# A change to a kernel

A Trainium2 kernel in raw Bass. Each change is traced through the code before it is run; then its result is given, and at the end why.

## The inputs

From the reference program:

~~~python
kernel_name = 'mk_flamingo_gated_d1_seqx_r4_baa6c3'
~~~

The reference program's inputs, by name, type and shape:

~~~text
x: float32 [64, 128, 256]
ctx_1024: float32 [64, 128, 256]
mask_BxS2_bf0: bool [64, 128]
g_xattn: float32 [1]
g_ffn: float32 [1]
L0_xattn_Wq: float32 [256, 1024]
L0_xattn_Wk: float32 [256, 1024]
L0_xattn_Wv: float32 [256, 1024]
L0_xattn_Wo: float32 [1024, 256]
L0_xattn_bo: float32 [256]
L0_ffn_w_gate: float32 [768, 256]
L0_ffn_w_up: float32 [768, 256]
L0_ffn_w_down: float32 [256, 768]
~~~

## The kernel

This version passes the check below. Parts that the changes do not touch are left out, as marked.

~~~python
from contextlib import ExitStack
import concourse.bass as bass
from concourse import mybir
ALU = mybir.AluOpType
ACT = mybir.ActivationFunctionType
F32 = mybir.dt.float32
F32R = mybir.dt.float32r
I16 = mybir.dt.int16
U16 = mybir.dt.uint16
U8 = mybir.dt.uint8
X = mybir.AxisListType.X
P = 128
NB = 4
HD = 64
SCALE = HD ** -0.5
FMAX = 3.4028234663852886e38
EPS = 1e-5
QMAX = 32767.0
# ... lines 19 to 24 stand in the diff
    if not isinstance(n, int) or n > 0:
        eng.wait_ge(s, n)
def attention(nc, x, ctx, mask, g_xattn, wq, wk, wv, wo, bo, w_ffn, ident, ones, x1_d, xn2_d, w_raw, amax_x):
    B, S, D = x.shape
    INNER = wq.shape[1]
    assert S == P and D == 2 * P and INNER % P == 0 and B % NB == 0
    KC = D // P
    NC = INNER // P
    G = B // NB
    U = G * NC
    T = NB * P
# ... lines 36 to 60 left out
    with ExitStack() as st:
        def sb(name, shape, dt=F32):
            return st.enter_context(nc.sbuf_tensor(name, shape, dt))
        def sem(name):
            return st.enter_context(nc.semaphore(name))
# ... lines 66 to 110 left out
        x_loaded = sem("x_loaded")
# ... lines 112 to 174 left out
        block = st.enter_context(nc.Block())
# ... lines 176 to 179 left out
            def load_x(g):
                sp.dma_start(x_in[:], x[bass.ds(g * NB, NB)].rearrange("b p d -> p b d")).then_inc(x_loaded, 16)
# ... lines 182 to 269 left out
            def high(g, i, n):
                b, before = nth(g, i)
                act.wait_ge(projected[b], before + 1)
                nc.scalar.activation(t_hi[n // KC][:, n % KC, :], proj[b][:], ACT.Copy).then_inc(high_done, 1)
# ... lines 274 to 355 left out
            def low(g, i, n, high_before):
                b, before = nth(g, i)
                dve.wait_ge(high_done, high_before + 1)
                nc.vector.tensor_tensor(t_lo[n // KC][:, n % KC, :], proj[b][:], t_hi[n // KC][:, n % KC, :].bitcast(F32),
                                        ALU.subtract).then_inc(copied[b], 1)
# ... lines 361 to 487 left out
            def product(b, before, stat, mov, n=KC):
                wait(pe, copied[b], before)
                passes = [(k, s, m) for k in range(n) for s, m in split(0, 1)]
                for j, (k, s, m) in enumerate(passes):
                    last = nc.tensor.matmul(proj[b][:], stat(s, k), mov(m, k), start=(j == 0), stop=(j == len(passes) - 1))
                last.then_inc(projected[b], 1)
# ... lines 494 to 598 left out
def two_buffers(eng, G, step):
    step(0, 0, False)
    step(1, 1, False)
    with eng.Fori(1, G // 2 - 1) as i:
        step(2 * i, 0, False)
# ... lines 604 to 617 stand in the diff
        last = nc.tensor.matmul(bank, stat(s, k), mov(m, k), start=(j == 0), stop=(j == len(passes) - 1))
    return last
def gate_products(nc, w_raw, ident, ones, xn2_d, n_x_d, gate_d, wup, wd, n_x, xT, stage, amax_x, ext_gate, s_x, G):
    I, KC = wup[0].shape[2], wup[0].shape[1]
    D = KC * P
    IC, T = I // P, NB * P
    RING = IC
    W1 = IC * D
    with ExitStack() as st:
        def sb(name, shape, dt=F32):
            return st.enter_context(nc.sbuf_tensor(name, shape, dt))
        def sem(name):
            return st.enter_context(nc.semaphore(name))
        wgate = [sb(f"wgate_{n}", [P, KC, I], F32R) for n in ("hi", "lo")]
        xin = sb("xin", [P, 2, NB, D])
# ... lines 633 to 638 stand in the diff
        w_high = sem("w_high2")
        w_copied = sem("w_copied")
        amax_local = sem("amax_local")
        amax_row = sem("amax_row")
        amax_top = sem("amax_top")
        amax_all = sem("amax_all")
        scale_step = sem("scale_step")
# ... lines 646 to 652 stand in the diff
        reduced = sem("reduced")
        n_x_stored = [sem(f"n_x_stored{b}") for b in range(2)]
        stored = [sem(f"gate_stored{b}") for b in range(2)]
        block = st.enter_context(nc.Block())
        HI = IC // 2
        targets = (wup, wgate)
        w_jobs = [("ug", m, k, h) for m in (1, 0) for k in range(KC) for h in range(2)] + [("d", i, 0, 0) for i in range(HI)]
        def weights(n, part):
            kind, m, k, h = w_jobs[n]
            if kind == "ug":
                return targets[m][part][:, k, h * HI * P:(h + 1) * HI * P], ring[n % RING][:, 0:HI * P]
            return wd[part][:, 2 * m * D:(2 * m + 2) * D], ring[n % RING][:]
        @block.sync
        def _(sp):
            def load(t, b):
                sp.dma_start(xin[:, b], xn2_d[:, t]).then_inc(x_loaded[b], 16)
            def step(t, b, more):
                if more:
# ... lines 671 to 677 stand in the diff
                sp.wait_ge(staged, IC * (t + 1))
                sp.dma_start(gate_d[:, t], stage[b][:]).then_inc(stored[b], 16)
            load(0, 0)
            load(1, 1)
            with sp.Fori(0, G // 2 - 1) as i:
# ... lines 683 to 686 left out
            for b in range(2):
                sp.wait_ge(stored[b], 8 * G - 16 * b)
                sp.wait_ge(n_x_stored[b], 8 * G)
        @block.scalar
        def _(act):
            for n in range(len(w_jobs)):
# ... lines 693 to 719 stand in the diff
            v = nc.vector
            v.tensor_reduce(a1[:], amax_x[:], X, ALU.max).then_inc(amax_local, 1)
            dve.wait_ge(amax_row, 1)
            v.tensor_reduce(a2[:], tr[0][0:1, 0:P], X, ALU.max).then_inc(amax_top, 1)
            dve.wait_ge(amax_all, 1)
            v.tensor_scalar(s_x[:], tr[1][:, 0:1], 1.0 / QMAX, TINY, ALU.mult, ALU.max).then_inc(scale_step, 1)
            dve.wait_ge(scale_step, 1)
            v.reciprocal(inv_x[:], s_x[:]).then_inc(scale_step, 1)
            dve.wait_ge(scale_step, 2)
            for n in range(len(w_jobs)):
# ... lines 730 to 740 stand in the diff
                    v.tensor_reduce(ext_gate[:, e, bass.ds(2 * t + h, 1)], stage[b][:, h * HI * T:(h + 1) * HI * T],
# ... lines 742 to 751 stand in the diff
            for n, (kind, m, k, h) in enumerate(w_jobs):
                if n == 1:
                    pe.wait_ge(amax_local, 1)
                    nc.tensor.transpose(tr[0][0:1, 0:P], a1[:], ident[:]).then_inc(amax_row, 1)
                if n == 3:
                    pe.wait_ge(amax_top, 1)
                    nc.tensor.matmul(tr[1][:, 0:1], ones[0:1, :], a2[:], start=True, stop=True).then_inc(amax_all, 1)
                if n >= RING:
                    pe.wait_ge(w_copied, n - RING + 1)
                for e in range(HI if kind == "ug" else 4):
                    if kind == "ug":
                        at = m * W1 + (h * HI + e) * D + k * P
                    else:
                        at = 2 * W1 + (e % 2) * I + (2 * m + e // 2) * P
                    last = nc.tensor.transpose(ring[n % RING][:, e * P:(e + 1) * P], w_raw[:, at:at + P], ident[:])
                last.then_inc(w_transposed, 1)
            def transpose_x(t, b):
                pe.wait_ge(x_loaded[b], 8 * (t - b) + 16)
                for k in range(KC):
                    wait(pe, x_int, KC * (t - 1) + k + 1)
                    for e in range(NB):
                        last = nc.tensor.transpose(tr[k][:, e * P:(e + 1) * P], xin[:, b, e, k * P:(k + 1) * P], ident[:])
                    last.then_inc(x_transposed, 1)
# ... lines 775 to 781 stand in the diff
                            lambda m, k: xT[b][m][:, k, :], KC).then_inc(product_done, 1)
            pe.wait_ge(scale_step, 1)
            transpose_x(0, 0)
            pe.wait_ge(w_copied, len(w_jobs))
            two_buffers(pe, G, step)
NEGATIVE_SILU = 0.279
def gate_scales(nc, ident, ones, gate_d, last_gate, ext_gate, s_x, s_g, k_g, k_p, s_p, G, N):
    with ExitStack() as st:
        def sb(name, shape, dt=F32):
            return st.enter_context(nc.sbuf_tensor(name, shape, dt))
        def sem(name):
            return st.enter_context(nc.semaphore(name))
        a1 = sb("a1g", [P, 2])
        a2 = sb("a2g", [P, 2])
# ... lines 796 to 799 left out
        a3 = sb("a3g", [P, 1])
# ... lines 801 to 820 left out
            def _(pe):
                pe.wait_ge(local, 2)
                nc.tensor.transpose(rows[0:2, :], a1[:], ident[:]).then_inc(row_done, 1)
                pe.wait_ge(spread_done, 1)
                nc.tensor.matmul(cols[:], ones[:], spread[:], start=True, stop=True).then_inc(overall, 1)
            @block.scalar
            def _(act):
                act.wait_ge(step_done, 8)
                nc.scalar.activation(sig_top[:], n_top[:], ACT.Sigmoid, scale=s_g[:, 0:1]).then_inc(top_sig, 1)
# ... lines 830 to 857 left out
        with ExitStack() as st2:
# ... lines 859 to 873 left out
            def _(sp):
                sp.wait_ge(slow_known, 1)
                with if_slow(sp):
                    with sp.Fori(0, G - 1) as t:
                        sp.wait_ge(prod_done, t + 1)
                        sp.dma_start(gate[:], gate_d[:, t]).then_inc(loaded, 16)
                    sp.wait_ge(prod_done, G)
                    sp.dma_start(gate[:], last_gate[:]).then_inc(loaded, 16)
            @block.tensor
            def _(pe):
                pe.wait_ge(slow_known, 1)
                with if_slow(pe):
                    pe.wait_ge(am_local, 1)
                    nc.tensor.transpose(rows[0:1, :], am1[:], ident[:]).then_inc(am_row, 1)
                    pe.wait_ge(am_topped, 1)
                    nc.tensor.matmul(cols[:, 0:1], ones[0:1, :], am_top[:], start=True, stop=True).then_inc(am_all, 1)
            @block.scalar
            def _(act):
                act.wait_ge(slow_known, 1)
                with if_slow(act):
                    with act.Fori(0, G) as t:
                        act.wait_ge(loaded, 16 * t + 16)
                        nc.scalar.activation(n_g[:], gate[:], ACT.Copy, scale=k_g[:, 0:1]).then_inc(rounded, 1)
                        act.wait_ge(rounded, t + 1)
                        nc.scalar.activation(sig[:], n_g[:], ACT.Sigmoid, scale=s_g[:, 0:1]).then_inc(sig_done, 1)
            @block.vector
            def _(dve):
                v = nc.vector
                dve.wait_ge(slow_known, 1)
                with if_slow(dve):
# ... lines 904 to 916 left out
                    v.tensor_copy(p_top[:], cols[:, 0:1]).then_inc(reduced, 1)
                    dve.wait_ge(reduced, G + 1)
# ... lines 919 to 922 left out
                    dve.wait_ge(step_done, n[0])
                chain(v.tensor_scalar(a3[:], p_top[:], unit_p[:, 0:1], 1.0 / QMAX, ALU.mult, ALU.mult))
                chain(v.tensor_scalar(s_p[:], a3[:], TINY, None, ALU.max))
# ... lines 926 to 1017 stand in the diff
                nc.scalar.activation(n_g[:, h], gate[:, h], ACT.Copy, scale=k_g[:, 0:1]).then_inc(rounded[h], 1)
            def sigmoid(t, h):
# ... lines 1020 to 1043 stand in the diff
            def silu(t, h):
                dve.wait_ge(sig_done[h], t + 1)
                wait(dve, silu_int[h], t)
                v.tensor_scalar(n_s[:, h], sig[:, h], 65536.0, 65535.0, ALU.mult, ALU.min).then_inc(sig_int[h], 1)
# ... lines 1048 to 1171 stand in the diff
            v.reciprocal(r_u[:], s_u[:]).then_inc(scale_step, 1)
# ... lines 1173 to 1211 stand in the diff
    n_u_loaded = [st.enter_context(nc.semaphore(f"n_u_loaded{b}")) for b in range(2)]
    x1_loaded = [st.enter_context(nc.semaphore(f"x1_loaded{b}")) for b in range(2)]
    def load(sp, t, b):
        sp.dma_start(n_u[b], n_u_d[:, t]).then_inc(n_u_loaded[b], 16)
    def load_x1(sp, t, b):
        sp.dma_start(x1[b], x1_d[:, group(t, G)]).then_inc(x1_loaded[b], 16)
    return n_u, x1, n_u_loaded, x1_loaded, load, load_x1
def down_products(nc, loads, g_ffn, ident, ones, n_h, res, n_p, wd, out, amax_hid, s_hid, G, IC):
    D = wd[0].shape[1] // IC
    KC, T = D // P, NB * P
    HJ = IC // 2
    H = HJ * T
    n_u, x1, n_u_loaded, x1_loaded, load, load_x1 = loads
    with ExitStack() as st:
        def sb(name, shape, dt=F32):
            return st.enter_context(nc.sbuf_tensor(name, shape, dt))
        def sem(name):
            return st.enter_context(nc.semaphore(name))
# ... lines 1230 to 1232 left out
        a1 = sb("a1o", [P, 1])
        a2 = sb("a2o", [1, 1])
        a3 = sb("a3o", [P, 1])
# ... lines 1236 to 1240 left out
        row = st.enter_context(nc.psum_tensor("row5", [1, P], F32))
        col = st.enter_context(nc.psum_tensor("col5", [P, 1], F32))
# ... lines 1243 to 1245 left out
        amax_row = sem("amax_row5")
        amax_top = sem("amax_top5")
        amax_all = sem("amax_all5")
        scale_step = sem("scale_step5")
        rounded = sem("rounded5")
# ... lines 1251 to 1254 left out
        stored = [sem(f"out_stored{b}") for b in range(2)]
        block = st.enter_context(nc.Block())
# ... lines 1257 to 1262 left out
            def step(t, b, more):
                if more:
                    sp.wait_ge(rounded, 2 * (t + 1))
                    load(sp, t + 2, b)
                if not (isinstance(t, int) and t == 0):
                    store(t - 1, 1 - b)
                    if not (isinstance(t, int) and t == G - 1):
                        load_x1(sp, t + 1, 1 - b)
# ... lines 1271 to 1284 left out
            def high(t, h):
                act.wait_ge(rounded, 2 * t + h + 1)
                wait(act, half_done, 2 * (t - 1) + h + 1)
                nc.scalar.activation(h_hi[:, h], n_h[:, h], ACT.Copy).then_inc(high_done, 1)
            def step(t, b, last):
                high(t, 1)
                if not last:
                    high(t + 1, 0)
# ... lines 1293 to 1315 left out
            def low(t, h):
                dve.wait_ge(high_done, 2 * t + h + 1)
                v.tensor_tensor(h_lo[:, h], n_h[:, h], h_hi[:, h].bitcast(F32), ALU.subtract).then_inc(low_done, 1)
# ... lines 1319 to 1345 left out
        def _(pe):
            def half(t, b, h):
# ... lines 1348 to 1351 left out
                for e in range(NB):
                    for j in range(HJ):
                        for n, (m, w) in enumerate(split(0, 1)):
                            at = (h * HJ + j) * D
# ... lines 1356 to 1359 left out
            def step(t, b, last):
                half(t, b, 0)
                half(t, b, 1)
            pe.wait_ge(amax_local, 1)
            nc.tensor.transpose(row[:], a1[:], ident[:]).then_inc(amax_row, 1)
            pe.wait_ge(amax_top, 1)
            nc.tensor.matmul(col[:], ones[0:1, :], a2[:], start=True, stop=True).then_inc(amax_all, 1)
            two_buffers(pe, G, step)
def program(nc, x, ctx, mask, g_xattn, g_ffn, wq, wk, wv, wo, bo, w_gate, w_up, w_down, out):
    B, S, D = x.shape
    I = w_up.shape[0]
    G, IC, KC, T = B // NB, I // P, D // P, NB * P
    N = IC * T
    assert G % 2 == 0 and G >= 8
    def dram(name, shape, dt=F32):
# ... lines 1375 to 1383 stand in the diff
        amax_x = sb("amax_x", [P, G])
        amax_hid = sb("amax_hid", [P, PAIRS * G])
        ext_gate = sb("ext_gate", [P, 2, 2 * G])
        amax_up = ext_gate[:].rearrange("p e n -> p (e n)")[:, 0:PAIRS * G]
        s_x, s_g, k_g, s_p, k_p, s_hid = (sb(n, [P, 1]) for n in ("s_x", "s_g", "k_g", "s_p", "k_p", "s_hid"))
        ident = sb("ident", [P, P])
        ones = sb("ones", [2, P])
        wd = [sb(f"wd_{n}", [P, IC * D], F32R) for n in ("hi", "lo")]
        w_raw = sb("w_raw", [P, 3 * IC * D])
        attention(nc, x, ctx, mask, g_xattn, wq, wk, wv, wo, bo, (w_up, w_gate, w_down), ident, ones, x1_d, xn2_d, w_raw, amax_x)
        gate = sb("gate", [P, N])
        stage = [sb(f"stage{b}", [P, N]) for b in range(2)]
        with ExitStack() as st1:
# ... lines 1397 to 1411 stand in the diff
            x1 = [a[:, half:half + NB * D].rearrange("p (b d) -> p b d", d=D) for a in stage]
            loads = down_loads(nc, st, n_u_d, x1_d, n_u_last, x1, G)
            def prefetch(sp):
# ... lines 1415 to 1422 stand in the diff
        down_products(nc, loads, g_ffn, ident, ones, n_h, res, n_p, wd, out, amax_hid, s_hid, G, IC)
INPUTS = ["x", "ctx_1024", "mask_BxS2_bf0", "g_xattn", "g_ffn", "L0_xattn_Wq", "L0_xattn_Wk", "L0_xattn_Wv", "L0_xattn_Wo",
          "L0_xattn_bo", "L0_ffn_w_gate", "L0_ffn_w_up", "L0_ffn_w_down"]
def kernel(**inputs):
# ... lines 1427 to 1439 left out
~~~

## The check

Each version is built for the chip and then run in the instruction-level simulator with its race detector on. The run must end, and the outputs must be finite and agree with the reference within bounds. A version can fail by a data race, a semaphore race, a deadlock, NaN or inf, wrong values, a read of memory that it has not written, or a refusal by the build. The simulator fills memory that was never written with NaN and refuses most reads of bytes that still belong to an earlier tile.

## Change 1, to the kernel above

~~~diff
--- before.py
+++ after.py
@@ -19,6 +19,7 @@
 TINY = 1e-12
 WBLOCK = 32
 WQMAX = 7.0
+LOW = 16
 def split(hi, lo):
     return [(hi, hi), (lo, hi), (hi, lo)]
 def wait(eng, s, n):
@@ -604,14 +605,6 @@
         step(2 * i + 1, 1, False)
     step(G - 2, 0, False)
     step(G - 1, 1, True)
-def skip_two(eng, G, step):
-    step(2, 0, False)
-    step(3, 1, False)
-    with eng.Fori(2, G // 2 - 1) as i:
-        step(2 * i, 0, False)
-        step(2 * i + 1, 1, False)
-    step(G - 2, 0, False)
-    step(G - 1, 1, True)
 def product(nc, bank, stat, mov, KC):
     passes = [(k, s, m) for k in range(KC) for s, m in split(0, 1)]
     for j, (k, s, m) in enumerate(passes):
@@ -633,6 +626,7 @@
         a1 = sb("a1", [P, 1])
         a2 = sb("a2", [1, 1])
         inv_x = sb("inv_x", [P, 1])
+        n_full = sb("n_full", [P, KC, T], I16)
         ring = [st.enter_context(nc.psum_tensor(f"ring{n}", [P, T], F32)) for n in range(RING)]
         tr = [st.enter_context(nc.psum_tensor(f"tr{k}", [P, T], F32)) for k in range(KC)]
         w_transposed = sem("w_transposed")
@@ -646,7 +640,7 @@
         x_loaded = [sem(f"xn2_loaded{b}") for b in range(2)]
         x_transposed = sem("x_transposed")
         x_int = sem("x_int")
-        x_high = sem("x_high")
+        x_split = sem("x_split")
         x_ready = sem("x_ready")
         product_done = sem("product_done")
         staged = sem("staged")
@@ -671,7 +665,7 @@
                     sp.wait_ge(x_transposed, KC * (t + 1))
                     load(t + 2, b)
                 last = isinstance(t, int) and t == G - 1
-                sp.wait_ge(x_int, KC * (t + 1))
+                sp.wait_ge(x_split, 2 * (t + 1))
                 sp.dma_start(n_x_d[:, 0] if last else n_x_d[:, 1:][:, t], n_x[:, b]).then_inc(n_x_stored[b], 16)
                 if last:
                     return
@@ -693,27 +687,30 @@
                 act.wait_ge(w_transposed, n + 1)
                 to, bank = weights(n, 0)
                 nc.scalar.activation(to, bank, ACT.Copy).then_inc(w_high, 1)
-            def quantise_x(t, b):
-                wait(act, n_x_stored[b], 8 * (t - b))
-                wait(act, x_ready, KC * (t - 1))
+            def quantise_x(t):
+                wait(act, x_split, 2 * t)
                 for k in range(KC):
                     act.wait_ge(x_transposed, KC * t + k + 1)
-                    nc.scalar.activation(n_x[:, b, k, :], tr[k][:], ACT.Copy, scale=inv_x[:, 0:1]).then_inc(x_int, 1)
+                    nc.scalar.activation(n_full[:, k, :], tr[k][:], ACT.Copy, scale=inv_x[:, 0:1]).then_inc(x_int, 1)
+            def widen_x(t, b, part):
                 wait(act, product_done, IC * (t - 1))
-                for k in range(KC):
-                    act.wait_ge(x_int, KC * t + k + 1)
-                    nc.scalar.activation(xT[b][0][:, k, :], n_x[:, b, k, :], ACT.Copy).then_inc(x_high, 1)
+                act.wait_ge(x_split, 2 * t + part + 1)
+                nc.scalar.activation(xT[b][part][:], n_x[:, b, part], ACT.Copy).then_inc(x_ready, 1)
             def step(t, b, last):
                 if not last:
-                    quantise_x(t + 1, 1 - b)
+                    quantise_x(t + 1)
                 for n in range(IC):
                     act.wait_ge(product_done, IC * t + n + 1)
                     if n == 0:
                         wait(act, reduced, 4 * (t - 1))
                         wait(act, stored[b], 8 * (t - b))
                     nc.scalar.activation(stage[b][:, n * T:(n + 1) * T], ring[n][:], ACT.Copy).then_inc(staged, 1)
+                    if not last and 1 <= n <= 2:
+                        widen_x(t + 1, 1 - b, n - 1)
             act.wait_ge(scale_step, 2)
-            quantise_x(0, 0)
+            quantise_x(0)
+            widen_x(0, 0, 0)
+            widen_x(0, 0, 1)
             two_buffers(act, G, step)
         @block.vector
         def _(dve):
@@ -730,11 +727,12 @@
                 dve.wait_ge(w_high, n + 1)
                 to, bank = weights(n, 1)
                 v.tensor_tensor(to, bank, weights(n, 0)[0].bitcast(F32), ALU.subtract).then_inc(w_copied, 1)
-            def low(t, b):
-                wait(dve, product_done, IC * (t - 1))
-                for k in range(KC):
-                    dve.wait_ge(x_high, KC * t + k + 1)
-                    v.tensor_tensor(xT[b][1][:, k, :], n_x[:, b, k, :], xT[b][0][:, k, :].bitcast(F32), ALU.subtract).then_inc(x_ready, 1)
+            def split_x(t, b):
+                dve.wait_ge(x_int, KC * (t + 1))
+                wait(dve, n_x_stored[b], 8 * (t - b))
+                wait(dve, x_ready, 2 * (t - 1))
+                v.tensor_scalar(n_x[:, b, 0], n_full[:], -LOW, None, ALU.bitwise_and).then_inc(x_split, 1)
+                v.tensor_scalar(n_x[:, b, 1], n_full[:], LOW - 1, None, ALU.bitwise_and).then_inc(x_split, 1)
             def extremes(t, b, h):
                 dve.wait_ge(staged, IC * t + (h + 1) * HI)
                 for e, op in enumerate((ALU.max, ALU.min)):
@@ -742,10 +740,10 @@
                                     X, op).then_inc(reduced, 1)
             def step(t, b, last):
                 if not last:
-                    low(t + 1, 1 - b)
+                    split_x(t + 1, 1 - b)
                 extremes(t, b, 0)
                 extremes(t, b, 1)
-            low(0, 0)
+            split_x(0, 0)
             two_buffers(dve, G, step)
         @block.tensor
         def _(pe):
@@ -775,7 +773,7 @@
             def step(t, b, last):
                 if not last:
                     transpose_x(t + 1, 1 - b)
-                pe.wait_ge(x_ready, KC * (t + 1))
+                pe.wait_ge(x_ready, 2 * (t + 1))
                 for n in range(IC):
                     wait(pe, staged, IC * (t - 1) + n + 1)
                     product(nc, ring[n][:], lambda s, k: wgate[s][:, k, n * P:(n + 1) * P],
@@ -926,92 +924,96 @@
                 chain(v.reciprocal(a4[:], s_p[:]))
                 chain(v.tensor_scalar(k_p[:], a4[:], unit_p[:, 0:1], None, ALU.mult))
 PAIRS = 3
-def up_product(nc, pe, pair, wup, xT, reads, done):
+RING = 4
+def up_pair(nc, pair, wup, xT, i):
     KC, T = wup[0].shape[1], NB * P
-    for i in range(PAIRS):
-        reads(i)
-        for e in range(2):
-            n = 2 * i + e
-            last = product(nc, pair[i][:, e * T:(e + 1) * T], lambda s, k: wup[s][:, k, n * P:(n + 1) * P],
-                           lambda m, k: xT[m][:, k, :], KC)
-        last.then_inc(done, 1)
+    for e in range(2):
+        n = 2 * i + e
+        last = product(nc, pair[:, e * T:(e + 1) * T], lambda s, k: wup[s][:, k, n * P:(n + 1) * P],
+                       lambda m, k: xT[m][:, k, :], KC)
+    return last
 class Ahead:
     def __init__(self, nc, st):
         self.loaded = [st.enter_context(nc.semaphore(f"x_ahead_loaded{b}")) for b in range(2)]
-        self.widened, self.high, self.ready = (st.enter_context(nc.semaphore(f"x_ahead_{n}")) for n in ("widened", "high", "ready"))
-def up_products(nc, n_x_d, gate_d, wup, n_x, xT, x_wide, gate, sig, stage, n_p, ahead, amax_up, s_g, k_g, k_p, G, IC):
+        self.ready = st.enter_context(nc.semaphore("x_ahead_ready"))
+def by_fours(eng, G, step):
+    step(0, 0, 0)
+    step(1, 1, 0)
+    with eng.Fori(0, G // 4 - 1) as i:
+        for j in range(2, 6):
+            step(4 * i + j, j % 4, i + j // 4)
+    for t in range(G - 2, G):
+        step(t, t % 4, t // 4)
+def up_products(nc, n_x_d, gate_d, up_d, wup, n_x, xT, gate, sig, n_s, stage, n_p, ahead, amax_up, s_g, k_g, k_p, G, IC):
     T = NB * P
     KC = wup[0].shape[1]
     H = IC * T // 2
     PN = 2 * T
-    assert IC == 2 * PAIRS
+    assert IC == 2 * PAIRS and G % 4 == 0
     with ExitStack() as st:
         def sb(name, shape, dt=F32):
             return st.enter_context(nc.sbuf_tensor(name, shape, dt))
         def sem(name):
             return st.enter_context(nc.semaphore(name))
         n_g = sb("n_g2", [P, 2, H], I16)
-        n_s = sb("n_s2", [P, 2, H], U16)
-        pair = [st.enter_context(nc.psum_tensor(f"pair{n}", [P, PN], F32)) for n in range(PAIRS)]
+        pair = [st.enter_context(nc.psum_tensor(f"pair{n}", [P, PN], F32)) for n in range(RING)]
         x_loaded = [sem(f"n_x_loaded{b}") for b in range(2)]
         gate_loaded = [sem(f"gate_loaded{h}") for h in range(2)]
-        x_widened = sem("x_widened")
-        x_high = sem("x_high2")
         x_ready = sem("x_ready2")
         product_done = sem("product_done2")
         staged = sem("staged2")
+        up_stored = sem("up_stored")
         reduced = sem("reduced2")
         rounded = [sem(f"gate_rounded{h}") for h in range(2)]
         sig_done = [sem(f"sig_done{h}") for h in range(2)]
         sig_int = [sem(f"sig_int{h}") for h in range(2)]
         silu_int = [sem(f"silu_int{h}") for h in range(2)]
         block = st.enter_context(nc.Block())
-        def kept(t):
+        def last_two(t):
             return isinstance(t, int) and t >= G - 2
+        def kept(t, r):
+            return r == 0 or last_two(t)
+        def staged_before(t, q):
+            if last_two(t):
+                return PAIRS * (G // 4 + t - (G - 2))
+            return PAIRS * q
+        def before(t, r, q):
+            if isinstance(t, int):
+                return t - 1, (t - 1) % 4, (t - 1) // 4
+            return t - 1, (r - 1) % 4, q - 1 if r == 0 else q
         @block.sync
         def _(sp):
             def load_x(t, b):
                 sp.dma_start(n_x[:, 1 - b], n_x_d[:, t]).then_inc(x_loaded[b], 16)
             def load_gate(t, h):
                 sp.dma_start(gate[:, h], gate_d[:, t - 1, h * H:(h + 1) * H]).then_inc(gate_loaded[h], 16)
-            def step(t, b, more):
-                if more:
-                    wait(sp, x_high, KC * t)
+            def store_up(t, q):
+                sp.wait_ge(staged, PAIRS * (q + 1))
+                sp.dma_start(up_d[:, bass.ds(q, 1)].rearrange("p o n -> p (o n)"), stage[0][:]).then_inc(up_stored, 16)
+            def step(t, r, q):
+                b = r % 2
+                if not last_two(t):
+                    wait(sp, x_ready, 2 * t)
                     load_x(t + 2, b)
-                for h in range(2):
-                    sp.wait_ge(rounded[h], t + 1)
-                    load_gate(t + 1, h)
+                if not (isinstance(t, int) and t == G - 1):
+                    for h in range(2):
+                        sp.wait_ge(rounded[h], t + 1)
+                        load_gate(t + 1, h)
+                if r == 1:
+                    store_up(t - 1, q)
             load_x(1, 1)
-            with sp.Fori(0, G // 2 - 1) as i:
-                for b in range(2):
-                    step(2 * i + b, b, True)
-            step(G - 2, 0, False)
+            by_fours(sp, G, step)
             for b in range(2):
-                sp.wait_ge(x_high, KC * (G - 2 + b))
-                sp.dma_start(n_x[:, 1 - b], n_x_d[:, b]).then_inc(ahead.loaded[b], 16)
-        @block.gpsimd
-        def _(gp):
-            def step(t, b, last):
-                if isinstance(t, int) and t == 0:
-                    return
-                gp.wait_ge(x_widened, t)
-                for k in range(KC):
-                    gp.wait_ge(x_high, KC * (t - 1) + k + 1)
-                    gp.tensor_tensor(xT[1 - b][1][:, k, :], x_wide[:, k, :], xT[1 - b][0][:, k, :].bitcast(F32), ALU.subtract).then_inc(x_ready, 1)
-            two_buffers(gp, G, step)
-            gp.wait_ge(ahead.widened, 1)
-            for k in range(KC):
-                gp.wait_ge(ahead.high, k + 1)
-                gp.tensor_tensor(xT[1][1][:, k, :], x_wide[:, k, :], xT[1][0][:, k, :].bitcast(F32), ALU.subtract).then_inc(ahead.ready, 1)
+                sp.wait_ge(x_ready, 2 * (G - 2 + b))
+                sp.dma_start(n_x[:, 1 - b], n_x_d[:, 1 + b]).then_inc(ahead.loaded[b], 16)
+            sp.wait_ge(up_stored, 16 * (G // 4))
         @block.scalar
         def _(act):
-            def high(t, b):
+            def widen(t, b):
                 act.wait_ge(x_loaded[b], 8 * t + 8 * b)
-                wait(act, x_ready, KC * (t - 1))
-                nc.scalar.activation(x_wide[:], n_x[:, 1 - b], ACT.Copy).then_inc(x_widened, 1)
                 wait(act, product_done, PAIRS * (t - 1))
-                for k in range(KC):
-                    nc.scalar.activation(xT[1 - b][0][:, k, :], n_x[:, 1 - b, k, :], ACT.Copy).then_inc(x_high, 1)
+                for part in range(2):
+                    nc.scalar.activation(xT[1 - b][part][:], n_x[:, 1 - b, part], ACT.Copy).then_inc(x_ready, 1)
             def round_gate(t, h):
                 wait(act, gate_loaded[h], 16 * t)
                 wait(act, silu_int[h], t)
@@ -1020,24 +1022,32 @@
                 act.wait_ge(rounded[h], t + 1)
                 wait(act, sig_int[h], t)
                 nc.scalar.activation(sig[:, h], n_g[:, h], ACT.Sigmoid, scale=s_g[:, 0:1]).then_inc(sig_done[h], 1)
-            def step(t, b, last):
+            def keep(t, r, q, i):
+                if not kept(t, r):
+                    return
+                act.wait_ge(product_done, PAIRS * t + i + 1)
+                if r == 0 or t == G - 2:
+                    wait(act, up_stored, 16 * q if r == 0 else 16 * (G // 4))
+                to = stage[1 if isinstance(t, int) and t == G - 1 else 0]
+                nc.scalar.activation(to[:, i * PN:(i + 1) * PN], pair[((r * PAIRS + i) % RING)][:], ACT.Copy).then_inc(staged, 1)
+            def step(t, r, q):
+                first = isinstance(t, int) and t == 0
                 for h in range(2):
                     round_gate(t, h)
+                    if not first:
+                        keep(*before(t, r, q), 2 * h)
                     sigmoid(t, h)
-                if not last:
-                    high(t + 1, 1 - b)
-                else:
-                    act.wait_ge(ahead.loaded[0], 16)
-                    act.wait_ge(x_ready, KC * (G - 1))
-                    nc.scalar.activation(x_wide[:], n_x[:, 1], ACT.Copy).then_inc(ahead.widened, 1)
-                    act.wait_ge(product_done, PAIRS * (G - 1))
-                    for k in range(KC):
-                        nc.scalar.activation(xT[1][0][:, k, :], n_x[:, 1, k, :], ACT.Copy).then_inc(ahead.high, 1)
-                if kept(t):
-                    for i in range(PAIRS):
-                        act.wait_ge(product_done, PAIRS * t + i + 1)
-                        nc.scalar.activation(stage[b][:, i * PN:(i + 1) * PN], pair[i][:], ACT.Copy).then_inc(staged, 1)
-            two_buffers(act, G, step)
+                    if h == 0 and not first:
+                        keep(*before(t, r, q), 1)
+                if not (isinstance(t, int) and t == G - 1):
+                    widen(t + 1, 1 - r % 2)
+            by_fours(act, G, step)
+            act.wait_ge(ahead.loaded[0], 16)
+            act.wait_ge(product_done, PAIRS * (G - 1))
+            for part in range(2):
+                nc.scalar.activation(xT[1][part][:], n_x[:, 1, part], ACT.Copy).then_inc(ahead.ready, 1)
+            for i in range(PAIRS):
+                keep(G - 1, 3, G // 4 - 1, i)
         @block.vector
         def _(dve):
             v = nc.vector
@@ -1048,124 +1058,153 @@
                 dve.wait_ge(sig_int[h], t + 1)
                 v.scalar_tensor_tensor(n_p[:, bass.ds(t, 1), h * H:(h + 1) * H].rearrange("p o n -> p (o n)"), n_g[:, h], k_p[:, 0:1],
                                        n_s[:, h], ALU.mult, ALU.mult).then_inc(silu_int[h], 1)
-            def maximum(t, b, i):
-                if kept(t):
-                    dve.wait_ge(staged, PAIRS * (t - (G - 2)) + i + 1)
-                    up = stage[b][:, i * PN:(i + 1) * PN]
-                else:
-                    dve.wait_ge(product_done, PAIRS * t + i + 1)
-                    up = pair[i][:]
-                v.tensor_reduce(amax_up[:, bass.ds(PAIRS * t + i, 1)], up, X, ALU.max, apply_absolute_value=True).then_inc(reduced, 1)
-            def step(t, b, last):
+            def maximum(t, r, i):
+                dve.wait_ge(product_done, PAIRS * t + i + 1)
+                v.tensor_reduce(amax_up[:, bass.ds(PAIRS * t + i, 1)], pair[(r * PAIRS + i) % RING][:], X, ALU.max,
+                                apply_absolute_value=True).then_inc(reduced, 1)
+            def step(t, r, q):
                 silu(t, 0)
-                maximum(t, b, 0)
+                maximum(t, r, 0)
                 silu(t, 1)
-                maximum(t, b, 1)
-                maximum(t, b, 2)
-            two_buffers(dve, G, step)
+                maximum(t, r, 1)
+                maximum(t, r, 2)
+            by_fours(dve, G, step)
         @block.tensor
         def _(pe):
-            def step(t, b, last):
-                wait(pe, x_ready, KC * t)
-                up_product(nc, pe, pair, wup, xT[1 - b], lambda i: wait(pe, reduced, PAIRS * (t - 1) + i + 1), product_done)
-            two_buffers(pe, G, step)
-def hidden_max(nc, ident, ones, n_x_d, n_u_d, wup, n_x, xT, x_wide, up, n_u, hid, n_p, ahead, prefetch, amax_up, amax_hid, s_x, s_p, s_hid, G, N):
+            def read_before(t, r, q, i):
+                n = PAIRS * t + i
+                if isinstance(n, int) and n < RING:
+                    return
+                pe.wait_ge(reduced, n - RING + 1)
+                at = before(*before(t, r, q)) if i == 0 else before(t, r, q)
+                if kept(*at[:2]):
+                    pe.wait_ge(staged, staged_before(at[0], at[2]) + (i - 1) % PAIRS + 1)
+            def step(t, r, q):
+                wait(pe, x_ready, 2 * t)
+                for i in range(PAIRS):
+                    read_before(t, r, q, i)
+                    up_pair(nc, pair[(r * PAIRS + i) % RING], wup, xT[1 - r % 2], i).then_inc(product_done, 1)
+            by_fours(pe, G, step)
+def hidden_max(nc, ident, ones, n_x_d, n_u_d, up_d, wup, n_x, xT, up, n_u, hid, n_p, ahead, prefetch, amax_up, amax_hid, s_x, s_p, s_hid, G, N):
     KC, T = wup[0].shape[1], NB * P
     PN = 2 * T
-    x_loaded, x_widened, x_high, x_ready = ahead.loaded, ahead.widened, ahead.high, ahead.ready
+    BUFS = 3
+    kept = [G - 2, G - 1] + list(range(0, G, 4))
+    again = [t for t in range(G) if t not in kept]
+    order = []
+    for n in range(len(kept)):
+        order += [("kept", n)] + [("again", m) for m in range(2 * n, 2 * n + 2) if m < len(again)]
+    order = order[:-1] if len(order) > G else order
+    order = [o for o in order if o != ("again", len(again) - 1)] + [("again", len(again) - 1)]
+    assert len(order) == G
+    place = {o: p for p, o in enumerate(order)}
+    def step_of(p):
+        kind, n = order[p]
+        return (kept if kind == "kept" else again)[n]
+    def by_magnitude(p):
+        return order[p][0] == "kept" or order[p][1] % 2 == 1
+    by_place = [p for p in range(G) if by_magnitude(p)]
+    def magnitudes(p):
+        return sum(by_magnitude(q) for q in range(p))
     with ExitStack() as st:
         def sb(name, shape, dt=F32):
             return st.enter_context(nc.sbuf_tensor(name, shape, dt))
         def sem(name):
             return st.enter_context(nc.semaphore(name))
-        a1 = sb("a1h", [P, 1])
-        a2 = sb("a2h", [1, 1])
-        a3 = sb("a3h", [P, 1])
-        s_u = sb("s_u", [P, 1])
-        r_u = sb("r_u", [P, 1])
-        k_u = sb("k_u", [P, 1])
-        pair = [st.enter_context(nc.psum_tensor(f"pair4{n}", [P, PN], F32)) for n in range(PAIRS)]
-        row = st.enter_context(nc.psum_tensor("row4", [1, P], F32))
-        col = st.enter_context(nc.psum_tensor("col4", [P, 1], F32))
+        scales = sb("scales_h", [P, 6])
+        a1, a3, s_u, r_u, k_u = (scales[:, n:n + 1] for n in range(5))
+        a2 = scales[0:1, 5:6]
+        p_abs = sb("p_abs", [P, 2, PN], U16)
+        u_abs = sb("u_abs", [P, 2, PN], U16)
+        pair = [st.enter_context(nc.psum_tensor(f"pair4{n}", [P, PN], F32)) for n in range(RING)]
         amax_local = sem("amax_local4")
         amax_row = sem("amax_row4")
         amax_top = sem("amax_top4")
         amax_all = sem("amax_all4")
         scale_step = sem("scale_step4")
+        up_loaded = [sem(f"up_loaded{b}") for b in range(2)]
+        x_ready = ahead.ready
         product_done = sem("product_done4")
         up_int = sem("up_int")
+        magnitude_done = sem("magnitude_done")
         hid_done = sem("hid_done")
         hid_reduced = sem("hid_reduced")
-        stored = [sem(f"n_u_stored{b}") for b in range(2)]
-        def slot(t):
-            return G - 2 + t if isinstance(t, int) and t < 2 else t - 2
-        def on_chip(t):
-            return isinstance(t, int) and t < 2
+        stored = [sem(f"n_u_stored{b}") for b in range(BUFS)]
         block = st.enter_context(nc.Block())
         @block.sync
         def _(sp):
-            def load_x(t, b):
-                sp.dma_start(n_x[:, 1 - b], n_x_d[:, slot(t)]).then_inc(x_loaded[b], 16)
-            def step(t, b, more):
-                if more and not on_chip(t):
-                    sp.wait_ge(x_high, KC * (t - 1))
-                    load_x(t + 2, b)
-                sp.wait_ge(up_int, PAIRS * (t + 1))
-                sp.dma_start(n_u_d[:, slot(t)], n_u[:, b]).then_inc(stored[b], 16)
-            for b in range(2):
-                step(b, b, True)
-            with sp.Fori(1, G // 2 - 1) as i:
-                for b in range(2):
-                    step(2 * i + b, b, True)
-            for b in range(2):
-                sp.wait_ge(stored[b], 32)
+            def load_up(n):
+                sp.wait_ge(up_int, PAIRS * (place["kept", n - 2] + 1))
+                sp.dma_start(up[n % 2][:], up_d[:, n - 2]).then_inc(up_loaded[n % 2], 16)
+            def load_x(m):
+                sp.wait_ge(x_ready, 2 * (m - 1))
+                sp.dma_start(n_x[:, (m + 1) % 2], n_x_d[:, again[m]]).then_inc(ahead.loaded[m % 2], 16)
+            for p, (kind, n) in enumerate(order):
+                sp.wait_ge(up_int, PAIRS * (p + 1))
+                sp.dma_start(n_u_d[:, step_of(p)], n_u[:, p % BUFS]).then_inc(stored[p % BUFS], 16)
+                if kind == "kept" and n + 2 < len(kept):
+                    load_up(n + 2)
+                if kind == "again" and n + 2 < len(again):
+                    load_x(n + 2)
+            for b in range(BUFS):
+                sp.wait_ge(stored[b], 16 * ((G - b + BUFS - 1) // BUFS))
             prefetch(sp)
-            for b in range(2):
-                step(G - 2 + b, b, False)
-            for b in range(2):
-                sp.wait_ge(stored[b], 8 * G)
-        @block.gpsimd
-        def _(gp):
-            def step(t, b, last):
-                if isinstance(t, int) and t <= 2:
-                    return
-                gp.wait_ge(x_widened, t - 1)
-                for k in range(KC):
-                    gp.wait_ge(x_high, KC * (t - 2) + k + 1)
-                    gp.tensor_tensor(xT[1 - b][1][:, k, :], x_wide[:, k, :], xT[1 - b][0][:, k, :].bitcast(F32), ALU.subtract).then_inc(x_ready, 1)
-            skip_two(gp, G, step)
         @block.scalar
         def _(act):
-            def high(t, b):
-                act.wait_ge(x_loaded[b], 8 * (t - b))
-                wait(act, x_ready, KC * (t - 2))
-                nc.scalar.activation(x_wide[:], n_x[:, 1 - b], ACT.Copy).then_inc(x_widened, 1)
-                wait(act, product_done, PAIRS * (t - 3))
-                for k in range(KC):
-                    nc.scalar.activation(xT[1 - b][0][:, k, :], n_x[:, 1 - b, k, :], ACT.Copy).then_inc(x_high, 1)
-            def step(t, b, last):
-                wait(act, stored[b], 8 * (t - b))
-                wait(act, hid_done, PAIRS * (t - 1))
+            def widen(m):
+                act.wait_ge(ahead.loaded[m % 2], 16 * (m // 2 + 1))
+                act.wait_ge(product_done, PAIRS * (m - 1))
+                for part in range(2):
+                    nc.scalar.activation(xT[(m + 1) % 2][part][:], n_x[:, (m + 1) % 2, part], ACT.Copy).then_inc(x_ready, 1)
+            def magnitude(p, part, source):
+                n = magnitudes(p)
+                wait(act, hid_reduced, PAIRS * (by_place[n - 2] + 1) if n >= 2 else 0)
+                nc.scalar.activation(p_abs[:, n % 2], n_p[:, step_of(p), part], ACT.Abs).then_inc(magnitude_done, 1)
+                nc.scalar.activation(u_abs[:, n % 2], source, ACT.Abs, scale=k_u[:, 0:1]).then_inc(magnitude_done, 1)
+            act.wait_ge(scale_step, 4)
+            for p, (kind, n) in enumerate(order):
+                wait(act, stored[p % BUFS], 16 * (p // BUFS))
                 for i in range(PAIRS):
+                    wait(act, hid_reduced, PAIRS * (p - BUFS) + i + 1)
                     part = slice(i * PN, (i + 1) * PN)
-                    if on_chip(t):
-                        source = up[b][:, part]
+                    if kind == "kept":
+                        wait(act, up_loaded[n % 2], 16 * (n // 2))
+                        source = up[n % 2][:, part]
                     else:
-                        act.wait_ge(product_done, PAIRS * (t - 2) + i + 1)
-                        source = pair[i][:]
-                    nc.scalar.activation(n_u[:, b, part], source, ACT.Copy, scale=k_u[:, 0:1]).then_inc(up_int, 1)
-                if not (isinstance(t, int) and (t == 0 or t >= G - 2)):
-                    high(t + 2, b)
-            act.wait_ge(scale_step, 4)
-            two_buffers(act, G, step)
+                        act.wait_ge(product_done, PAIRS * n + i + 1)
+                        source = pair[(PAIRS * n + i) % RING][:]
+                    if i == PAIRS - 1 and by_magnitude(p):
+                        magnitude(p, part, source)
+                    nc.scalar.activation(n_u[:, p % BUFS, part], source, ACT.Copy, scale=k_u[:, 0:1]).then_inc(up_int, 1)
+                if p == 0:
+                    widen(1)
+                elif kind == "again" and n + 2 < len(again):
+                    widen(n + 2)
         @block.vector
         def _(dve):
             v = nc.vector
+            def part(i):
+                return slice(i * PN, (i + 1) * PN)
+            def times(p, i):
+                n = PAIRS * p + i
+                wait(dve, hid_reduced, n - PAIRS + 1)
+                dve.wait_ge(up_int, n + 1)
+                v.tensor_tensor(hid[:, part(i)], n_p[:, step_of(p), part(i)], n_u[:, p % BUFS, part(i)], ALU.mult).then_inc(hid_done, 1)
+            def largest(p, i):
+                n = PAIRS * p + i
+                dve.wait_ge(hid_done, n + 1 - magnitudes(p))
+                v.tensor_reduce(amax_hid[:, n:n + 1], hid[:, part(i)], X, ALU.max, apply_absolute_value=True).then_inc(hid_reduced, 1)
+            def largest_product(p, i):
+                n, m = PAIRS * p + i, magnitudes(p)
+                wait(dve, hid_reduced, n - PAIRS + 1)
+                dve.wait_ge(magnitude_done, 2 * (m + 1))
+                v.tensor_tensor_reduce(hid[:, part(i)], p_abs[:, m % 2], u_abs[:, m % 2], 1.0, 0.0, ALU.mult, ALU.max,
+                                       amax_hid[:, n:n + 1]).then_inc(hid_reduced, 1)
             v.tensor_reduce(a1[:], amax_up[:], X, ALU.max).then_inc(amax_local, 1)
             dve.wait_ge(amax_row, 1)
-            v.tensor_reduce(a2[:], row[:], X, ALU.max).then_inc(amax_top, 1)
+            v.tensor_reduce(a2[:], pair[2][0:1, 0:P], X, ALU.max).then_inc(amax_top, 1)
             dve.wait_ge(amax_all, 1)
-            v.tensor_scalar(a3[:], col[:], s_x[:, 0:1], 1.0 / QMAX, ALU.mult, ALU.mult).then_inc(scale_step, 1)
+            v.tensor_scalar(a3[:], pair[3][:, 0:1], s_x[:, 0:1], 1.0 / QMAX, ALU.mult, ALU.mult).then_inc(scale_step, 1)
             dve.wait_ge(scale_step, 1)
             v.tensor_scalar(s_u[:], a3[:], TINY, None, ALU.max).then_inc(scale_step, 1)
             dve.wait_ge(scale_step, 2)
@@ -1173,39 +1212,33 @@
             dve.wait_ge(scale_step, 3)
             v.tensor_scalar(k_u[:], r_u[:], s_x[:, 0:1], None, ALU.mult).then_inc(scale_step, 1)
             v.tensor_tensor(s_hid[:], s_p[:], s_u[:], ALU.mult).then_inc(scale_step, 1)
-            def step(t, b, last):
-                def part(i):
-                    return slice(i * PN, (i + 1) * PN)
-                def times(i):
-                    n = PAIRS * t + i
-                    wait(dve, hid_reduced, n - PAIRS + 1)
-                    dve.wait_ge(up_int, n + 1)
-                    v.tensor_tensor(hid[:, part(i)], n_p[:, bass.ds(slot(t), 1), part(i)].rearrange("p o n -> p (o n)"),
-                                    n_u[:, b, part(i)], ALU.mult).then_inc(hid_done, 1)
-                def largest(i):
-                    n = PAIRS * t + i
-                    dve.wait_ge(hid_done, n + 1)
-                    v.tensor_reduce(amax_hid[:, bass.ds(n, 1)], hid[:, part(i)], X, ALU.max,
-                                    apply_absolute_value=True).then_inc(hid_reduced, 1)
-                times(0)
-                for i in range(1, PAIRS):
-                    times(i)
-                    largest(i - 1)
-                largest(PAIRS - 1)
-            two_buffers(dve, G, step)
+            for p in range(G):
+                times(p, 0)
+                times(p, 1)
+                largest(p, 0)
+                if by_magnitude(p):
+                    largest(p, 1)
+                    largest_product(p, 2)
+                else:
+                    times(p, 2)
+                    largest(p, 1)
+                    largest(p, 2)
         @block.tensor
         def _(pe):
-            def step(t, b, last):
-                pe.wait_ge(x_ready, KC * (t - 1))
-                def pair_read(i):
-                    if not (isinstance(t, int) and t == 2):
-                        pe.wait_ge(up_int, PAIRS * (t - 1) + i + 1)
-                up_product(nc, pe, pair, wup, xT[1 - b], pair_read, product_done)
             pe.wait_ge(amax_local, 1)
-            nc.tensor.transpose(row[:], a1[:], ident[:]).then_inc(amax_row, 1)
+            nc.tensor.transpose(pair[2][0:1, 0:P], a1[:], ident[:]).then_inc(amax_row, 1)
             pe.wait_ge(amax_top, 1)
-            nc.tensor.matmul(col[:], ones[0:1, :], a2[:], start=True, stop=True).then_inc(amax_all, 1)
-            skip_two(pe, G, step)
+            nc.tensor.matmul(pair[3][:, 0:1], ones[0:1, :], a2[:], start=True, stop=True).then_inc(amax_all, 1)
+            for m in range(len(again)):
+                pe.wait_ge(x_ready, 2 * (m + 1))
+                for i in range(PAIRS):
+                    n = PAIRS * m + i
+                    if n in (2, 3):
+                        pe.wait_ge(scale_step, 1)
+                    if n >= RING:
+                        at, part = divmod(n - RING, PAIRS)
+                        pe.wait_ge(up_int, PAIRS * place["again", at] + part + 1)
+                    up_pair(nc, pair[n % RING], wup, xT[(m + 1) % 2], i).then_inc(product_done, 1)
 def group(t, G):
     return G - 1 if isinstance(t, int) and t == 0 else t - 1
 def down_loads(nc, st, n_u_d, x1_d, n_u, x1, G):
@@ -1375,9 +1408,10 @@
         return nc.dram_tensor(name, shape, dt, kind="Internal").ap()
     x1_d = dram("x1_d", (P, G, NB, D))
     xn2_d = dram("xn2_d", (P, G, NB, D))
-    n_x_d = dram("n_x_d", (P, G, D // P, T), I16)
+    n_x_d = dram("n_x_d", (P, G, 2, D // P, T), I16)
     gate_d = dram("gate_d", (P, G, N))
     n_u_d = dram("n_u_d", (P, G, IC * T), I16)
+    up_d = dram("up_d", (P, G // 4, N))
     with ExitStack() as st:
         def sb(name, shape, dt=F32):
             return st.enter_context(nc.sbuf_tensor(name, shape, dt))
@@ -1397,15 +1431,15 @@
             def sb1(name, shape, dt=F32, side="left"):
                 return st1.enter_context(nc.sbuf_tensor(name, shape, dt, side=side))
             wup = [sb1(f"wup_{n}", [P, KC, I], F32R) for n in ("hi", "lo")]
-            n_x = sb1("n_x", [P, 2, KC, T], I16)
+            n_x = sb1("n_x", [P, 2, 2, KC, T], I16)
             xT = [[sb1(f"xT{n}{b}", [P, KC, T], F32R) for n in ("hi", "lo")] for b in range(2)]
             gate_products(nc, w_raw, ident, ones, xn2_d, n_x_d, gate_d, wup, wd, n_x, xT, [stage[0], gate], amax_x, ext_gate, s_x, G)
             gate_scales(nc, ident, ones, gate_d, gate, ext_gate, s_x, s_g, k_g, k_p, s_p, G, N)
             n_p = st.enter_context(nc.sbuf_tensor("n_p", [P, G, N], I16, side="right"))
             sig = w_raw[:, 0:N].rearrange("p (h n) -> p h n", h=2)
-            x_wide = w_raw[:, N:N + KC * T].rearrange("p (k n) -> p k n", k=KC)
+            n_s = w_raw[:, N:N + N // 2].bitcast(U16).rearrange("p (h n) -> p h n", h=2)
             ahead = Ahead(nc, st1)
-            up_products(nc, n_x_d, gate_d, wup, n_x, xT, x_wide, gate[:].rearrange("p (h n) -> p h n", h=2), sig, stage,
+            up_products(nc, n_x_d, gate_d, up_d, wup, n_x, xT, gate[:].rearrange("p (h n) -> p h n", h=2), sig, n_s, stage,
                         n_p, ahead, amax_up, s_g, k_g, k_p, G, IC)
             half = N // 2
             n_u_last = [a[:, 0:half].bitcast(I16) for a in stage]
@@ -1415,8 +1449,8 @@
                 for b in range(2):
                     loads[4](sp, b, b)
                     loads[5](sp, b, b)
-            n_u = w_raw[:, 0:N].bitcast(I16).rearrange("p (b n) -> p b n", b=2)
-            hidden_max(nc, ident, ones, n_x_d, n_u_d, wup, n_x, xT, x_wide, stage, n_u, gate, n_p, ahead, prefetch, amax_up, amax_hid,
+            n_u = w_raw[:].bitcast(I16).rearrange("p (b n) -> p b n", b=3)
+            hidden_max(nc, ident, ones, n_x_d, n_u_d, up_d, wup, n_x, xT, stage, n_u, gate, n_p, ahead, prefetch, amax_up, amax_hid,
                        s_x, s_p, s_hid, G, N)
         n_h = gate[:, 0:N // 2].bitcast(I16).rearrange("p (h n) -> p h n", h=2)
         res = [sb(f"res{b}", [P, NB, D]) for b in range(2)]
~~~

### Trace

Step 1. The hunks, in order.
- `LOW = 16` is new, and `skip_two` goes.
- Gate phase: new `n_full` I16 [P, KC, T]; `x_high` becomes `x_split`. ACT's `quantise_x` writes `n_full`, DVE's `split_x` writes both halves of `n_x`, and ACT's `widen_x` fills `xT`. PE waits `x_ready` at `2 * (t + 1)`.
- Up phase: `pair` is a ring of four, loops go by fours, `x_wide` and the GpSimd blocks go. `up_d`, `up_stored`, `keep` and `staged_before` are new, `maximum` always reads PSUM, and `n_s` moves into `w_raw`.
- Hidden phase: static `order`, three `n_u` buffers, `p_abs`, `u_abs`, `tensor_tensor_reduce`, and row/column scratch in `pair[2]` and `pair[3]`.
- Allocation: `n_x_d` and `n_x` gain a dimension of 2, `up_d` is added, and `n_u` spans all of `w_raw`.

Step 2. Does `split_x` order its buffers? `quantise_x(t)` waits `x_split` 2t, so both reads of `n_full` for t-1 are done. `split_x` waits `x_int` KC*(t+1), the older store through `n_x_stored[b]`, and `x_ready` 2(t-1), which is `widen_x(t-2)`, the last reader of that `n_x` buffer. For t=2 that is 2, reached by `widen_x(0)`. SP stores after `x_split` 2(t+1). `widen_x(t+1)` waits `product_done` IC*t, so readers of that `xT` from t-1 are finished. These orders close.

Step 3. Can the gate phase hang? ACT in step t quantises t+1, copies n=0 and n=1, then widens part 0, and after n=2 part 1. DVE does `split_x(t+1)` before `extremes(t, b, 0)`, and needs only `x_int` just issued, a store of t-1 and `x_ready` 2t from the earlier step. PE has `x_ready` 2(t+1) before its products of t. At t=0 the two explicit `widen_x(0, 0, ...)` calls supply it. There is no cycle.

Step 4. Is the split numerically right? `& -LOW` leaves a multiple of 16 and `& (LOW - 1)` leaves 0..15, and the sum is the old integer for negatives too in two's complement. The Trainium skill's page on DVE scalar operands says that bit-vector mode passes raw bits and takes an immediate as a raw 32-bit pattern; low 16 bits are written back for the 16-bit stream it describes. The high part has at most 12 significant bits with its trailing zeros dropped. How the builder encodes -16 as an integer immediate is not printed; this is a residual risk.

Step 5. Do indices agree between phases? Slot 0 of `n_x_d` is group G-1, slot 1+t is group t. Up step t loads slot t; step 0 uses `xT[1]`, left by odd G-1. `load_x(1, 1)` fills `n_x[:, 0]`, then `load_x(t + 2, b)` waits `x_ready` 2t, meaning `widen(t)` has read that buffer. `x_loaded[b]` needs 16 at t=1 and t=2, 32 at t=3: counts match. The ahead loads take slots 1 and 2, which are `again[0]` and `again[1]`.

Step 6. Ring reuse in the up phase. n = 3t+i, and 12q is a multiple of 4, so `(r * PAIRS + i) % RING` is n%4. At t=1, i=1: n=4 displaces n=0; waits are `reduced` 1 and `staged` 1. In the loop at j=2, i=0: the occupant is step 4q, part 2, and `before(*before(...))` gives r=0; `staged` must reach 3q+3. At t=G-1, i=1: the occupant is G-2 part 0, `staged` 3*(G//4)+1. All are the right counts.

Step 7. Does `stage[0]` survive until stored? `keep` at r=0 waits `up_stored` 16*q; SP stores in the r=1 step after `staged` 3(q+1). At t=G-2 the wait is 16*(G//4), all stores. For r=1 `before` returns the same q, so symbolic steps agree with j=5. ACT's keeps follow both `round_gate` calls that SP waits for before its store. Progress holds: PE's wait on `staged` for step t-2 is served in ACT's step t-1.

Step 8. `maximum` now waits only `product_done`; `keep` waits `product_done` and, at `r == 0` or `t == G - 2`, `up_stored`. For kept steps DVE and ACT may read the same `pair` bank with nothing between them. The former version had DVE read the staged copy. The PSUM page of the Trainium skill says that reads by ScalarE and VectorE of one bank and quadrant raise `PSUM_COLLISION`. The two accesses are both reads, so no value depends on their order; whether the check counts a read-read overlap as a bank conflict is not shown. `keep(t, ..., 0)` sits after `round_gate(t+1, 0)`, which needs `silu_int[0]` at t+1, and DVE issues `maximum(t, r, 0)` right after that silu. Overlap is therefore quite possible. This remains open as the chief danger.

Step 9. Hidden order with G=16: kept [14, 15, 0, 4, 8, 12], ten again steps, order k0 a0 a1 k1 ... a8 k5 a9, sixteen entries. G=8 gives eight. `up_d[:, n - 2]` matches kept step 4(n-2), and `up_loaded` needs 16*(n//2). `widen(1)` needs only `ahead.loaded[1]` 16; `widen(n+2)` needs products through again n, already consumed by ACT, so it cannot block itself.

Step 10. DVE counts. Every magnitude place does two `times`, so `hid_done` n+1-magnitudes(p) is exact: p=0 magnitude gives 1, 2; p=1 starts at n=3 with 3. `largest_product` waits `magnitude_done` 2(m+1), and ACT waits `hid_reduced` of `by_place[n-2]` before reusing `p_abs`. `n_u` reuse waits both `stored` and `hid_reduced` 3(p-3)+i+1. The product of rounded magnitudes equals the absolute product, since the rounding is taken as symmetric. The operands are U16 SBUF tiles with an fp32 result.

Step 11. PSUM: four pairs of 4 KiB fill the 16 KiB. The scratch in `pair[2]` and `pair[3]` is protected by `if n in (2, 3)` with `scale_step` 1; DVE has read both by then.

Step 12. SBUF in the hidden phase, if G=16: n_p 98304, gate and stages 36864, wd 12288, w_raw 18432, wup 12288, xT 16384, n_x 8192 make 202752. `p_abs` and `u_abs` add 8192; ident, ones, the amax and scale tiles add 1560, or 1728 padded to 32 bytes; `scales_h` adds 24 or 32. The sum is at most 212704, against about 208 KiB. It fits narrowly. `w_raw` as I16 is 9216 = 3*3072, and `n_s` gets its 3072 U16 values.

Step 13. Does prefetch overwrite live `stage`? SP first waits every `stored`, and each store followed all `up_int` of its place, which follows ACT's reads in queue order. It closes.

Step 14. Forecast: every write is ordered with its readers by a traced count, and no hang was found. The riskiest new access is DVE's PSUM read beside ACT's in `keep`; the following PE write is closed by `pe.wait_ge(staged, ...)` together with `reduced`. A bank conflict between the two readers would be the first failure, with the integer immediate behind it. A pass is the likelier result.

Verdict before the run: it passes the check (chance of passing: 64 in 100).

### Result

The version failed with a data race.

~~~text
PsumBankConflict: PSUM bank conflict (core 0): Activation READ(pair0) and the earlier DVE READ(pair0) both use PSUM bank 0, partitions 0-31, and nothing orders them: the earlier instruction is DVE instruction #1913 and engine Activation is only synchronized with DVE instructions through #1912.
Prior Instruction I-5464 : DVE TensorReduce wait:S[product_done2]>=1 out=[dt.float32@ext_gate_set:[[64, 128], [1, 1]]] in=[dt.float32@pair0_set:[[1024, 128], [1, 1024]]] op=AluOpType.max axis=AxisListType.X apply_absolute_value=True  update:S[reduced2]++1
Current Instruction I-5262 : ACT Activation wait:S[product_done2]>=1 out=[dt.float32@stage0_set:[[3072, 128], [1, 1024]]] in=[dt.float32@pair0_set:[[1024, 128], [1, 1024]], 0, 1, 0] func=ActivationFunctionType.Copy  update:S[staged2]++1
~~~

## Trying a fix

Step 8 found it: the message's DVE `TensorReduce` and Activation copy to `stage0` both read `pair0`, each behind only `product_done2` >= 1. The repair must order them; `keep` waiting for `reduced` serves every kept part with `maximum`'s count, without `staged` arithmetic in DVE.

~~~diff
--- before.py
+++ after.py
@@ -1026,5 +1026,5 @@
                 if not kept(t, r):
                     return
-                act.wait_ge(product_done, PAIRS * t + i + 1)
+                act.wait_ge(reduced, PAIRS * t + i + 1)
                 if r == 0 or t == G - 2:
                     wait(act, up_stored, 16 * q if r == 0 else 16 * (G // 4))
~~~

DVE increments `reduced` once per part after its own `product_done` wait, so PE's write, DVE's read and ACT's read form one chain. DVE's reads of step t need only gates that ACT finished in step t, while `keep` runs later, so no cycle appears. PE still waits for `staged` before overwriting. The main risk is a hidden fault in the hidden phase, whose `tensor_tensor_reduce` and zero-count `product_done` wait have not been confirmed. Chance of passing: 82 in 100.

The patched version passed the check.

The run confirms the order and the counts in simulation; the patched version was not run on a chip. The patch cures the fault. It gives up only ACT's freedom to copy a kept part before or during DVE's reduce. The forecast's "need only gates that ACT finished in step t" is incomplete: `maximum` also waits for PE through `product_done`.

## Why change 1 failed

Two engines that access one PSUM bank in the same quadrant at the same time conflict, reads against reads included, so the check asks for a wait that orders them. The rule comes from the message and from the PSUM page of the Trainium skill. Before the change a kept step was protected because DVE waited for `staged` and read `stage[b]`, not the bank.

A chip would be harmed if the reads overlap (not run): the page reports `PSUM_COLLISION` for ScalarE-read with VectorE-read, and wrong data for colliding readers.

The trace in hindsight. Step 8 left its finding open. It wrote "The two accesses are both reads, so no value depends on their order". That holds for which read goes first, but not for reads that overlap: the PSUM page it cites says that colliding reads return mostly wrong data. It also wrote that whether the check counts such an overlap "is not shown"; the message shows that it counts.

Step 14 then named that conflict as the first failure to expect, yet rested its forecast of a pass on writes being ordered with their readers. The printed lines sufficed: two waits on the same `product_done` value, one `pair`, two engines, and no wait between them.

Step 7 has a false sentence, that ACT's keeps follow both `round_gate` calls: the keeps of parts 0 and 1 come before `round_gate(t, 1)`, and only part 2 follows both. No cycle comes of it, also with the wait on `reduced`. The ring counts of step 6 and the SBUF sum of step 12 hold, and the message's 64-wide `ext_gate` confirms G=16. The integer immediate of step 4, named as a second risk, is unchanged in the patched version, which passed.

To carry over. When a change gives a second engine an access to a PSUM bank, as here where it used to read a staged SBUF copy, look for a semaphore ordering the two engines' accesses, and treat an unordered read against a read in one bank and quadrant as a conflict, since the two may overlap.
